# A change to a kernel

A Trainium2 kernel in raw Bass. Each change is traced through the code before it is run; then its result is given, and at the end why.

## The inputs

From the reference program:

~~~python
kernel_name = 'mk_pixart_seq_d1_seqx_r4_915f68'
~~~

The reference program's inputs, by name, type and shape:

~~~text
x: float32 [4, 512, 256]
cond_1024: float32 [4, 256]
ctx_768: float32 [4, 512, 192]
L0_xcond_ln1_w: float32 [256]
L0_xcond_ln1_b: float32 [256]
L0_xcond_g1_w: float32 [256, 256]
L0_xcond_g1_b: float32 [256]
L0_xcond_b1_w: float32 [256, 256]
L0_xcond_b1_b: float32 [256]
L0_xcond_ln2_w: float32 [256]
L0_xcond_ln2_b: float32 [256]
L0_xcond_g2_w: float32 [256, 256]
L0_xcond_g2_b: float32 [256]
L0_xcond_b2_w: float32 [256, 256]
L0_xcond_b2_b: float32 [256]
L0_xcond_sa_wq: float32 [256, 1024]
L0_xcond_sa_wkv: float32 [256, 2048]
L0_xcond_sa_wo: float32 [1024, 256]
L0_xcond_sa_bo: float32 [256]
L0_xcond_ca_lnc_w: float32 [192]
L0_xcond_ca_lnc_b: float32 [192]
L0_xcond_ca_wq: float32 [256, 1024]
L0_xcond_ca_wkv: float32 [192, 2048]
L0_xcond_ca_wo: float32 [1024, 256]
L0_xcond_ca_bo: float32 [256]
L0_xcond_ff_w1: float32 [256, 1024]
L0_xcond_ff_b1: float32 [1024]
L0_xcond_ff_w2: float32 [1024, 256]
L0_xcond_ff_b2: float32 [256]
~~~

## The kernel

This version passes the check below. Parts that the changes do not touch are left out, as marked.

~~~python
import concourse.bass as bass
from concourse import mybir
from contextlib import ExitStack
F32 = mybir.dt.float32
F32R = mybir.dt.float32r
ALU = mybir.AluOpType
ACT = mybir.ActivationFunctionType
AX = mybir.AxisListType
NB = 4
N = 512
TT = N // 128
D = 256
KT = D // 128
DC = 192
CK = DC // KT
DH = 64
H = 16
NP = H // 2
FF = 4 * D
FT = FF // 128
# ... lines 21 to 23 left out
WPACK = WQKV + D
PAIRS = 2 * NP * NB
QUADS = PAIRS // 2
JOBS = 2 * QUADS
# ... lines 28 to 30 left out
def build(nc, x_d, ctx_d, pack_d, cond_d, ada_d, cols_d, ctxln_d, rows_d, w1_d, w2_d, rope_d, out_d):
    stack = ExitStack()
    with stack:
        attention_only = ExitStack()
        def sb(name, shape, dt=F32, where=stack):
            return where.enter_context(nc.sbuf_tensor(name, shape, dt))
        def sem(name):
            return stack.enter_context(nc.semaphore(name))
        x = sb("x", [128, NB, TT, D])
# ... lines 40 to 49 left out
        bias_rows = sb("bias_rows", [128, 3, D])
# ... lines 51 to 56 left out
        z = sb("z", [128, TT, D])
# ... lines 58 to 66 left out
        w_raw = asb("w_raw", [128, 4, 2 * D])
        tmp = asb("tmp", [128, 2, 2, N])
# ... lines 69 to 72 left out
        w_hi = asb("w_hi", [128, 2, 4 * D + 32], F32R)
        w_lo = asb("w_lo", [128, 2, 4 * D + 32], F32R)
        rope = asb("rope", [128, 2, N])
        eo = asb("eo", [128, 2, N])
        v = asb("v", [128, 2, TT, D])
        probs = asb("probs", [128, TT, 2, N])
        acc = asb("acc", [128, 2, 2, N])
        max_rows = asb("max_rows", [128, N], F32R)
        pick = asb("pick", [128, 128], F32R)
        ones = asb("ones", [128, DH])
# ... lines 83 to 90 left out
        w1_hi = sb("w1_hi", [128, KT, FF], F32R)
        w1_lo = sb("w1_lo", [128, KT, FF], F32R)
        w2_hi = sb("w2_hi", [128, FT, D], F32R)
        w2_lo = sb("w2_lo", [128, FT, D], F32R)
        w1_raw = sb("w1_raw", [128, KT, FF])
        w2_raw = sb("w2_raw", [128, FT, D])
# ... lines 97 to 99 left out
        ada_w = probs[:, 0:2, :, :].rearrange("p m k d -> p (m k d)")\
            .rearrange("p (m k d) -> p m k d", m=4, k=KT)
        rope_rows = acc[:, 0, 0, 0:2 * TT * 32].rearrange("p (s t f) -> p s t f", s=2, t=TT)
        y = z.rearrange("p t d -> p (t d)").rearrange("p (r n) -> p r n", r=2)
        raw_qk = lo.bitcast(F32)
        def w_of(tensor, m):
            return tensor[:, m // 2, m % 2 * 2 * D:(m % 2 + 1) * 2 * D]
        def tmp_of(j):
            return probs[:, 2:4, :, :] if j == 1 else tmp
        def eo_of(j):
            return acc[:, 1, :, :] if j == 1 else eo
        ps = stack.enter_context(nc.psum_tensor("ps", [128, 8, N], F32))
        def is_pair(g):
            return 0 <= g < PAIRS
        def is_quad(u):
            return 0 <= u < QUADS
        def is_job(j):
            return 0 <= j < JOBS
        def is_wide(u):
            return QUADS // 2 <= u < QUADS - 1
        def wide_banks(u, part):
            return ((4, 2) if 2 * u - 2 in SWAPPED else (6, 2))[part]
        def v_ps(u, tt):
            if is_wide(u):
                return ps[:, wide_banks(u, tt % 2) + tt // 2, 0:D]
            return ps[:, (3 if u == QUADS - 1 else 5) + tt // 2, tt % 2 * D:(tt % 2 + 1) * D]
        def v_half(u, part):
            if is_wide(u):
                bank = wide_banks(u, part)
                return slice(part, TT, 2), ps[:, bank:bank + 2, 0:D]
            bank = (3 if u == QUADS - 1 else 5) + part
            return slice(2 * part, 2 * part + 2), ps[:, bank, :].rearrange("p (t d) -> p t d", t=2)
        def sum_ps(g):
            return ps[:, {PAIRS - 1: 6, PAIRS - 4: 4}.get(g, 0), :]
        def av_ps(g):
            return ps[:, 5 if g == PAIRS - 3 else 1, :]
        ada_ps = (ps[:, 0, :], ps[:, 1, :])
        last_ps = (ps[:, 7, :], ps[:, 6, :])
        def is_rest(j):
            return j % 2 == 0 and j >= JOBS // 2
        def out_ps(u, r):
            return last_ps[r] if u == QUADS - 1 else ps[:, 5 + r, :]
        def job_bank(j, e):
            if j == 2:
                return (0, 2)[e]
            p = j - 4
            if p in SWAPPED and is_rest(j):
                return 6 + e
# ... lines 148 to 153 stand in the diff
            return ps[:, (6 if n >= LAST - 1 else 2, 7)[r], :]
        def score_ps(i):
            return ps[:, 2 * (i % 2):2 * (i % 2) + 2, :]
        def peak_ps(i):
            return ps[:, 4 + 2 * (i % 2):6 + 2 * (i % 2), :]
        ada_in = sem("ada_in")
        ada2_in = sem("ada2_in")
        cols_in = sem("cols_in")
        ctx_ln_in = sem("ctx_ln_in")
        ctx_ln_kept = sem("ctx_ln_kept")
        rope_in = sem("rope_in")
        rows_in = sem("rows_in")
        x_in = [sem(f"x_in{b}") for b in range(NB)]
# ... lines 167 to 199 left out
        added = sem("added")
        last_added = sem("last_added")
# ... lines 202 to 206 left out
        corrected = sem("corrected")
        inverted = sem("inverted")
        o_ready = sem("o_ready")
        o_high = sem("o_high")
        o_low = sem("o_low")
        o_projected = sem("o_projected")
        o_added = sem("o_added")
        ffw_loaded = sem("ffw_loaded")
        ffw2_loaded = sem("ffw2_loaded")
        ffw_high = sem("ffw_high")
        ffw_split = sem("ffw_split")
        hid_mm = sem("hid_mm")
        hid_ready = sem("hid_ready")
# ... lines 220 to 226 stand in the diff
        order = [(X, b, 0) for b in range(NB)]
        order += [(C, b, 0) for b in range(NB)]
        order += [(X, b, 0) for b in range(NB)]
        order += [(X, b, 1) for b in range(NB)]
        LAST = len(order) - 1
        def norm_of(kind, sublayer, b):
            return NB + b if kind == C else (b, 2 * NB + b, 3 * NB + b)[sublayer]
        norm_at = {NB - 1: (0, 1, 1)}
        for b in range(NB):
            norm_at[norm_of(C, 0, b)] = (5 + 4 * b, 6 + 4 * b, 7 + 4 * b)
            p = QUADS - 5 + 2 * b
            norm_at[norm_of(X, 1, b)] = (p, p + 1, p + 1)
        norm_at[norm_of(X, 2, 0)] = (PAIRS - 5, PAIRS - 4, PAIRS - 4)
        norm_at[norm_of(X, 2, 1)] = (PAIRS - 3, PAIRS - 2, PAIRS - 2)
        norm_at[norm_of(X, 2, 2)] = (PAIRS - 1, None, None)
        stats_in = {at[0]: n for n, at in norm_at.items()}
        rows_in_period = {at[1]: n for n, at in norm_at.items()}
        turned_in = {at[2]: n for n, at in norm_at.items()}
        low_in = {at[2] + 1: n for n, at in norm_at.items() if at[2]}
        bias_in = {at[0] + 3: n for n, at in norm_at.items() if n >= NB and at[1] is not None and order[n][0] == X}
        bias_in.update({13: 0, 16: 1, 21: 2, 23: 3})
        bias_in.pop(PAIRS - 2)
        bias_in[PAIRS - 1] = norm_of(X, 2, 0)
        v_in = {2 * u - 1: u for u in range(QUADS - 1) if 2 * u - 1 not in SWAPPED and 2 * u - 2 not in SWAPPED}
        v_in.update({2 * u - 2: u for u in range(QUADS) if 2 * u - 2 in SWAPPED})
# ... lines 252 to 257 stand in the diff
        place = (1, 0, 2, 3)
        split_in = {}
        for w in range(NP - 1):
            swapped = 8 * w + 6 in SWAPPED
            split_in[8 * w + 3] = (w + 1, 1)
            split_in[8 * w + 4] = (w + 1, 0)
            split_in[8 * w + (5 if swapped else 6)] = (w + 1, 2)
            split_in[8 * w + (10 if swapped and 8 * w + 10 in SWAPPED else 9)] = (w + 1, 3)
        def source(n):
            kind, b, _ = order[n]
            return (x[:, b, :, :], 128) if kind == X else (ctx_in[:, :, :], 128)
        def quad(u):
            w, b = divmod(u, NB)
# ... lines 271 to 273 left out
        def refine_rstd(eng, n):
            eng.wait_ge(ln_guess, 3 * n + 3)
            eng.tensor_tensor(newton[:, :], rstd[:, :], rstd[:, :], ALU.mult).then_inc(ln_newton, 1)
            eng.wait_ge(ln_newton, STEPS * n + 1)
            eng.tensor_tensor(newton[:, :], newton[:, :], var_eps[:, :], ALU.mult).then_inc(ln_newton, 1)
            eng.wait_ge(ln_newton, STEPS * n + 2)
            eng.tensor_scalar(newton[:, :], newton[:, :], -0.5, 1.5, ALU.mult, ALU.add).then_inc(ln_newton, 1)
            eng.wait_ge(ln_newton, STEPS * n + 3)
            eng.tensor_tensor(rstd[:, :], newton[:, :], rstd[:, :], ALU.mult).then_inc(ln_newton, 1)
            eng.wait_ge(ln_newton, STEPS * n + 4)
            eng.tensor_tensor(newton[:, :], mean_var[:, :, 0], rstd[:, :], ALU.mult).then_inc(ln_newton, 1)
            eng.wait_ge(ln_newton, STEPS * n + 5)
            eng.tensor_scalar(centre[:, :], newton[:, :], -1.0, None, ALU.mult).then_inc(ln_newton, 1)
        def norm_split(eng, n, r):
            kind, b, _ = order[n]
            rows = source(n)[1]
            high, low = (xn_hi, xn_lo) if kind == X else (ctx_hi, ctx_lo)
            eng.wait_ge(ln_scaled, 2 * n + r + 1)
            eng.tensor_tensor(low[0:rows, b, r, :], y[0:rows, r, :], high[0:rows, b, r, :], ALU.subtract)\
               .then_inc(ln_split, 1)
        def low_weights(eng, w, m):
            eng.wait_ge(w_high, 4 * w + place[m] + 1)
            if m < 2:
                for kt in range(KT):
                    c = slice(kt * D, (kt + 1) * D)
                    split = eng.tensor_tensor(w_of(w_lo, m)[:, c].rearrange("p (e a f) -> p e a f", e=2, a=4),
                                              w_raw[:, m, c].rearrange("p (a e f) -> p e a f", e=2, a=4),
                                              w_of(w_hi, m)[:, c].rearrange("p (e a f) -> p e a f", e=2, a=4),
                                              ALU.subtract)
                split.then_inc(w_split, 1)
# ... lines 304 to 309 stand in the diff
            def load_weights(w):
                raw = w_raw.rearrange("p m (k a c) -> p m k a c", k=KT, a=2)
                for a in range(2):
                    pack = pack_d[2 * w + a]
                    if w < NP // 2:
                        for kt in range(KT):
                            sp.dma_start(raw[:, 0:3, kt, a, :],
                                         pack[:, kt * QKV:(kt + 1) * QKV].rearrange("p (m c) -> p m c", m=3))\
                              .then_inc(w_loaded, 16)
                    else:
                        sp.dma_start(raw[:, 0, :, a, :], pack[:, 0:KT * 128].rearrange("p (k c) -> p k c", k=KT))\
                          .then_inc(w_loaded, 16)
                        first, second = KT * 128, KT * 128 + 256
                        for rows, kt, src, at in ((slice(0, CK), 0, slice(0, CK), first),
# ... lines 324 to 326 left out
                            sp.dma_start(raw[rows, 1:3, kt, a, :],
                                         pack[src, at:at + 256].rearrange("p (m c) -> p m c", m=2))\
                              .then_inc(w_loaded, 16)
            def load_out_weights(w):
                sp.dma_start(w_raw[:, 3, :].rearrange("p (a c) -> p a c", a=2),
                             pack_d[2 * w:2 * w + 2, :, WQKV:WPACK].rearrange("a p c -> p a c"))\
                  .then_inc(wo_loaded, 16)
            def load_ctx(b):
                sp.dma_start(ctx_in[:, :, :], ctx_d[b].rearrange("(t p) d -> p t d", p=128)).then_inc(ctx_loaded, 16)
            def load_ctx_ln():
                for rows, r, src in ((slice(0, CK), 0, slice(0, CK)), (slice(CK, 128), 0, slice(0, 128 - CK)),
                                     (slice(0, 64), 1, slice(128 - CK, CK)), (slice(64, 128), 1, slice(128 - CK, CK))):
                    sp.dma_start(ctx_ln[rows, r, :, :], ctxln_d[src]).then_inc(ctx_ln_in, 16)
            def land(j):
                u, k = j // 2, 1 - j % 2
                sp.wait_ge(rotated, 2 * j + 2)
                for a in range(2):
                    g = 2 * u + a
                    if g >= 4:
                        sp.wait_ge(scored, 4 * (g - 4) + 4)
                    sp.dma_start(raw_qk[:, g % 4, k, :], eo_of(j)[64 * a:64 * a + 64, :, :]).then_inc(landed[a], 16)
            def land_max(g):
                sp.wait_ge(maxed, 4 * g + 4)
                if g == 0:
                    sp.wait_ge(const_ready, 6)
                else:
                    sp.wait_ge(scored, 4 * (g - 1) + 4)
                for h in range(2):
                    sp.dma_start(max_rows[DH * h:DH * h + 1, :].bitcast(F32), neg_max[:, g % 2, h, :])\
                      .then_inc(max_landed, 16)
            def load_x(b):
                sp.dma_start(x[:, b, :, :], x_d[b].rearrange("(t p) d -> p t d", p=128)).then_inc(x_in[b], 16)
# ... lines 359 to 370 left out
            for p in range(PAIRS):
                if is_pair(p + 1):
                    land_max(p + 1)
                if p % 8 == 1 and p // 8 < NP - 1:
                    w = p // 8
                    sp.wait_ge(w_split, 4 * w + 3)
# ... lines 377 to 379 left out
                if p == 3:
                    load_ctx_ln()
                if p % 8 == 3 and p // 8 < NP - 1:
                    w = p // 8
                    sp.wait_ge(w_split, 4 * w + 4)
                    load_out_weights(w + 1)
                n = rows_in_period.get(p)
                if n is not None and order[n][0] == C and order[n][1] + 1 < NB:
                    sp.wait_ge(ln_rows, TT * (n + 1))
                    load_ctx(order[n][1] + 1)
                if p == PAIRS - 6:
                    sp.wait_ge(w_split, 4 * NP)
                    sp.dma_start(w1_raw[:, :, :], w1_d).then_inc(ffw_loaded, 16)
# ... lines 393 to 404 stand in the diff
            pool.memset(ident[:, :], 0.0).then_inc(const_ready, 1)
            pool.memset(pick[:, :].bitcast(F32), 1.0).then_inc(const_ready, 1)
            pool.memset(max_rows[:, :].bitcast(F32), 0.0).then_inc(const_ready, 1)
            pool.memset(ones[:, :], 1.0).then_inc(const_ready, 1)
            pool.wait_ge(const_ready, 5)
            pool.affine_select(out=ident[:, :], in_=ident[:, :], compare_op=ALU.not_equal, fill=1.0,
                               base=0, pattern=[[-1, 128]], channel_multiplier=1).then_inc(const_ready, 1)
            def add_probs(g, i):
                if i == 1:
                    pool.wait_ge(exped, 4 * g + 2)
                    if g > 1:
                        pool.wait_ge(summed, g - 1)
                    elif g == 0:
                        pool.wait_ge(rope_wide, 2)
                    pool.tensor_tensor(acc[:, g % 2, :, :], probs[:, 0, :, :], probs[:, 1, :, :], ALU.add)\
                        .then_inc(added, 1)
                else:
                    pool.wait_ge(exped, 4 * g + i + 1)
                    pool.wait_ge(added, 3 * g + i - 1)
                    pool.tensor_tensor(acc[:, g % 2, :, :], acc[:, g % 2, :, :], probs[:, i, :, :], ALU.add).then_inc(added, 1)
            def rotate(j):
# ... lines 426 to 429 left out
                    pool.wait_ge(landed[0], 16 * j)
                    pool.wait_ge(landed[1], 16 * j)
                pool.tensor_tensor(eo[:, 0, :], tmp[:, 0, 0, :], tmp[:, 1, 1, :], ALU.subtract).then_inc(rotated, 1)
                pool.tensor_tensor(eo[:, 1, :], tmp[:, 0, 1, :], tmp[:, 1, 0, :], ALU.add).then_inc(rotated, 1)
            def add_bias(n):
                b = order[n][1]
                sublayer = sum(1 for kind, _, _ in order[:n] if kind == X) // NB
                pool.wait_ge(rows_in, 16)
                pool.wait_ge(ln_rows, TT * (n + 1))
                if sublayer == 0:
                    pool.wait_ge(o_added, 2 * (NB + b) + 2)
                pool.tensor_tensor(x[:, b, :, :], x[:, b, :, :],
# ... lines 442 to 448 stand in the diff
                    add_probs(p, 1)
# ... lines 450 to 457 stand in the diff
                    add_bias(bias_in[p])
                if is_job(p + 4):
                    rotate(p + 4)
            norm_split(pool, 0, 0)
            refine_rstd(pool, 1)
            pool.wait_ge(w_split, 2)
            low_weights(pool, 0, 2)
            rotate(0)
            pool.wait_ge(ln_split, 4)
            low_weights(pool, 0, 3)
            refine_rstd(pool, 2)
            rotate(2)
            norm_split(pool, 2, 0)
            norm_split(pool, 2, 1)
            rotate(3)
            pool.wait_ge(qk_high, 2)
            pool.tensor_tensor(lo[:, 1, :, :], raw_qk[:, 1, :, :], hi[:, 1, :, :], ALU.subtract).then_inc(qk_low_1, 1)
# ... lines 475 to 477 left out
            norm_split(pool, LAST - 1, 0)
            norm_split(pool, LAST - 1, 1)
            add_bias(LAST - 1)
            refine_rstd(pool, LAST)
            norm_split(pool, LAST, 0)
            norm_split(pool, LAST, 1)
            add_bias(LAST)
        @block.scalar
        def _(act):
# ... lines 487 to 494 left out
            def guess_rstd(n):
                act.wait_ge(ln_step, STATS * (n + 1))
                act.activation(var_eps[:, :], mean_var[:, :, 1], ACT.Identity, bias=eps[:, :]).then_inc(ln_guess, 1)
                act.activation(rstd[:, :], mean_var[:, :, 1], ACT.Ln, bias=eps[:, :]).then_inc(ln_guess, 1)
                act.wait_ge(ln_guess, 3 * n + 2)
                act.activation(rstd[:, :], rstd[:, :], ACT.Exp, scale=-0.5).then_inc(ln_guess, 1)
# ... lines 501 to 503 left out
            def norm_rows(n):
                src, rows = source(n)
# ... lines 506 to 508 left out
                for tt in range(TT):
                    if order[n][0] == C:
                        act.activation(z[:, tt, DC:D], src[:, tt, 128:DC], ACT.Identity, bias=centre[:, tt:tt + 1],
                                       scale=rstd[:, tt:tt + 1])
                    act.activation(z[:, tt, 0:src.shape[-1]], src[:, tt, :], ACT.Identity, bias=centre[:, tt:tt + 1],
                                   scale=rstd[:, tt:tt + 1]).then_inc(ln_rows, 1)
            def norm(n, r):
                kind, b, ada = order[n]
                rows = source(n)[1]
# ... lines 518 to 523 left out
                high = (xn_hi if kind == X else ctx_hi)[0:rows, b, r, :]
                turned_rows = ln_ps(n, r)[0:rows, :]
                act.activation(y[0:rows, r, :], turned_rows, ACT.Identity, bias=shift, scale=scale)
                act.activation(high, turned_rows, ACT.Identity, bias=shift, scale=scale).then_inc(ln_scaled, 1)
            def split_weights(w, m):
# ... lines 529 to 542 left out
                if m < 2:
                    for kt in range(KT):
                        c = slice(kt * D, (kt + 1) * D)
# ... lines 546 to 550 left out
            def exp(g, i):
                act.wait_ge(scored, 4 * g + i + 1)
                if g > 0:
                    act.wait_ge(averaged, 4 * (g - 1) + i + 1)
                    act.wait_ge(added, 3 * (g - 1) + max(i, 1))
                act.activation(probs[:, i, :, :], score_ps(i), ACT.Exp, scale=SCALE).then_inc(exped, 1)
# ... lines 557 to 578 left out
            def keep_v(u, part):
# ... lines 580 to 582 left out
                tokens, banks = v_half(u, part)
                act.copy(v[:, u % 2, tokens, :], banks).then_inc(v_kept[part], 1)
            def split_ffw(m, c):
                cut = slice(c * N, (c + 1) * N)
                if m == 0:
                    act.wait_ge(v_projected, 2 * QUADS)
                    act.wait_ge(ffw_loaded, 16)
                    high, raw = w1_hi.rearrange("p k f -> p (k f)"), w1_raw.rearrange("p k f -> p (k f)")
                else:
                    act.wait_ge(ffw2_loaded, 16)
                    high, raw = w2_hi.rearrange("p k f -> p (k f)"), w2_raw.rearrange("p k f -> p (k f)")
                act.copy(high[:, cut], raw[:, cut]).then_inc(ffw_high, 1)
            def period(p):
                u = p // 2
                if is_pair(p):
                    for i in range(TT):
# ... lines 599 to 604 stand in the diff
                    keep_ctx_ln()
                rows_first = p in rows_in_period and order[rows_in_period[p]][0] == C
                if rows_first:
                    high_o(p - 1)
                if is_pair(p + 2):
                    high_qk(p + 2)
                if p in split_in:
                    split_weights(*split_in[p])
                if is_pair(p - 1) and not rows_first:
# ... lines 614 to 624 stand in the diff
                if p in v_in:
                    keep_v(v_in[p], 0)
                    keep_v(v_in[p], 1)
                if p == PAIRS - 4:
                    for c in range(4):
                        split_ffw(0, c)
            act.wait_ge(const_ready, 1)
            guess_rstd(0)
            norm_rows(0)
            act.wait_ge(rope_in, 32)
            for s in range(2):
                act.copy(eo[:, s, :].rearrange("p (t h f) -> p t h f", t=TT, h=4),
                         rope_rows[:, s, :, :].unsqueeze(2).broadcast_to([128, TT, 4, 32])).then_inc(rope_wide, 1)
# ... lines 638 to 644 left out
            act.copy(rope[:, :, :], ps[:, 5:7, :]).then_inc(rope_kept, 1)
            guess_rstd(1)
# ... lines 647 to 655 left out
            guess_rstd(2)
# ... lines 657 to 680 left out
            guess_rstd(LAST)
# ... lines 682 to 693 left out
        def _(pe):
            def modulate(m):
                a = m // 2
                pe.wait_ge(*((ada_in, 32), (ada2_in, 16))[a])
                for kt in range(KT):
                    for kc in range(KT):
                        mm = pe.matmul(ada_ps[a][:, (m * KT + kt) * NB:(m * KT + kt + 1) * NB],
                                       ada_w[:, m, kc, kt * 128:(kt + 1) * 128], cond[:, kc, :],
                                       start=(kc == 0), stop=(kc == KT - 1))
                mm.then_inc(ada_mm, 1)
            def turn_rope():
                pe.wait_ge(const_ready, 6)
                pe.wait_ge(rope_wide, 2)
                for s in range(2):
                    for tt in range(TT):
                        mm = pe.transpose(ps[:, 5 + s, tt * 128:(tt + 1) * 128],
                                          eo[:, s, tt * 128:(tt + 1) * 128], ident[:, :])
                mm.then_inc(rope_turned, 1)
# ... lines 712 to 715 left out
            def norm(n, r):
                rows = source(n)[1]
# ... lines 718 to 726 left out
                for tt in range(TT):
                    mm = pe.transpose(out[0:rows, tt * 128:(tt + 1) * 128],
                                      z[:, tt, r * rows:(r + 1) * rows], ident[:, :])
                mm.then_inc(ln_turned, 1)
            def project(j):
# ... lines 732 to 737 left out
                for e in range(2):
                    if j == 1:
                        pe.wait_ge(roped, e + 1)
                    for kt in range(KT if whole else 1):
                        c = slice(kt * 256 + e * 128, kt * 256 + (e + 1) * 128)
                        mm = parts(job_ps(j, e), w_of(w_hi, k)[:, c], w_of(w_lo, k)[:, c], a_hi[:, b, kt, :], a_lo[:, b, kt, :],
                                   kt == 0, whole and kt == KT - 1)
                    if whole:
                        mm.then_inc(projected, 1)
            halves = (slice(0, 64), slice(64, 128))
            def project_rest(j):
                b = quad(j // 2)[1]
                for n, (w_, a_) in enumerate(((w_hi, ctx_hi), (w_hi, ctx_lo), (w_lo, ctx_hi))):
                    for e, half in enumerate(halves):
                        c = slice(256 + e * 128, 256 + (e + 1) * 128)
                        mm = pe.matmul(job_ps(j, e), w_of(w_, 1)[half, c], a_[half, b, 1, :], start=False, stop=(n == 2))
                        if n == 2:
                            mm.then_inc(projected, 1)
            def project_3(e, kt):
# ... lines 757 to 762 left out
                mm = parts(job_ps(3, e), w_of(w_hi, 0)[:, c], w_of(w_lo, 0)[:, c], xn_hi[:, 1, kt, :], xn_lo[:, 1, kt, :],
                           kt == 0, kt == 1)
                if kt == 1:
                    mm.then_inc(projected, 1)
            def project_v(u):
# ... lines 768 to 772 left out
                for tt in (0, 2, 1, 3) if is_wide(u) else range(TT):
                    cut = slice(tt * 128, (tt + 1) * 128)
                    first = is_wide(u) or tt % 2 == 0
                    for kt in range(1 if phase == 1 else KT):
                        c = slice(kt * 256, (kt + 1) * 256)
                        for n, (a_, w_) in enumerate(((a_hi, w_hi), (a_hi, w_lo), (a_lo, w_hi))):
                            mm = pe.matmul(v_ps(u, tt), a_[:, b, kt, cut], w_of(w_, 2)[:, c],
                                           start=first and kt == 0 and n == 0, stop=(phase == 0 and kt == KT - 1 and n == 2),
                                           skip_group_check=True)
                    if phase == 0 and tt % 2 == 1:
                        mm.then_inc(v_projected, 1)
            def project_v_rest(u):
                b = quad(u)[1]
                for t in range(2):
                    for n, (a_, w_) in enumerate(((ctx_hi, w_hi), (ctx_hi, w_lo), (ctx_lo, w_hi))):
                        for r, half in enumerate(halves):
                            cut = slice((2 * r + t) * 128, (2 * r + t + 1) * 128)
                            mm = pe.matmul(v_ps(u, 2 * r + t), a_[half, b, 1, cut], w_of(w_, 2)[half, 256:512],
                                           start=False, stop=(n == 2), skip_group_check=True)
                            if n == 2 and (t == 1 if not is_wide(u) else r == 1):
                                mm.then_inc(v_projected, 1)
            def project_out(u, r):
# ... lines 795 to 799 left out
                for t in range(2):
                    cut = slice((2 * r + t) * 128, (2 * r + t + 1) * 128)
                    for a in range(2):
                        c = slice(a * D, (a + 1) * D)
                        slot = (2 * u + a) % 3
                        mm = parts(out[:, t * D:(t + 1) * D], o_hi[:, slot, cut], o_lo[:, slot, cut],
                                   w_of(w_hi, 3)[:, c], w_of(w_lo, 3)[:, c], a == 0, a == 1)
                mm.then_inc(o_projected, 1)
            def left_in(p, first):
# ... lines 809 to 812 left out
                if p in out_in:
                    for r in range(2):
                        if 5 + r in (first, first + 1):
                            pe.wait_ge(o_added, 2 * out_in[p] + r + 1)
                if p in v_in:
                    u = v_in[p]
                    for part in range(2):
                        if (wide_banks(u, part) == first if is_wide(u) else (3 if u == QUADS - 1 else 5) + part in (first, first + 1)):
                            pe.wait_ge(v_kept[part], u + 1)
            def score(g, kt):
# ... lines 823 to 855 left out
                for h in range(2):
                    mm = pe.matmul(out[:, h, :], k_lo[half[h], cut], q_hi[half[h], :], start=False, stop=True)
                mm.then_inc(scored, 1)
            def peak(g, i):
# ... lines 860 to 877 left out
                else:
                    pe.wait_ge(maxed, 4 * g + i - 1)
                cut = slice(i, N, TT)
                out = peak_ps(i)
                for h in range(2):
                    half = slice(DH * h, DH * h + DH)
                    mm = pe.matmul(out[:, h, :], hi[half, g % 2, 0, cut], hi[half, g % 2, 1, :], start=True, stop=True)
                mm.then_inc(peaked, 1)
            def total(g):
                pe.wait_ge(added, 3 * g + (3 if g < PAIRS - 1 else 1))
                if g == PAIRS - 4:
                    pe.wait_ge(maxed, 4 * (g + 2) + 3)
                elif is_pair(g + 1):
# ... lines 891 to 902 stand in the diff
                if kt == 0:
                    pe.wait_ge(v_kept[0], u + 1)
                    pe.wait_ge(v_kept[1], u + 1)
                    pe.wait_ge(exped, 4 * g + 3)
                elif kt == 3:
                    pe.wait_ge(exped, 4 * g + 4)
                for h in range(2):
                    c = a * 128 + h * DH
                    mm = pe.matmul(av_ps(g)[DH * h:DH * h + DH, :], v[:, u % 2, kt, c:c + DH], probs[:, kt, h, :],
                                   start=(kt == 0), stop=(kt == TT - 1))
                mm.then_inc(averaged, 1)
            def period(p):
                u = p // 2
# ... lines 916 to 920 left out
                if is_pair(p - 1):
                    total(p - 1)
# ... lines 923 to 941 left out
            def warm(count):
                pe.wait_ge(const_ready, 6)
                for _ in range(count):
                    pe.matmul(ps[:, 1, :], pick[:, :], max_rows[:, :], start=True, stop=True)
# ... lines 946 to 972 left out
            def mlp(b):
                pe.wait_ge(ln_split, 2 * (norm_of(X, 2, 0) + b) + 2)
                def hidden(f):
# ... lines 976 to 980 left out
                        pe.wait_ge(o_low, PAIRS - 1)
                    if b == 0 and f == 2:
                        pe.wait_ge(av_kept, PAIRS)
                    if b == 0 and f == 3:
                        pe.wait_ge(ln_scaled, 2 * (LAST - 1))
                    cut = slice(f * 128, (f + 1) * 128)
                    for kt in range(KT):
                        mm = parts(hid_ps(f), w1_hi[:, kt, cut], w1_lo[:, kt, cut],
                                   xn_hi[:, b, kt, :], xn_lo[:, b, kt, :], kt == 0, kt == KT - 1)
                    mm.then_inc(hid_mm, 1)
                def down(f, tokens=range(TT)):
                    if f == 0 and b > 0:
# ... lines 993 to 1016 stand in the diff
                    pe.wait_ge(ffw_split, 2)
                    blocks(0, 1)
                    project_out(QUADS - 1, 0)
                    project_out(QUADS - 1, 1)
                    blocks(1, 3)
                    pe.wait_ge(o_added, 2 * QUADS)
                    norm(LAST - 1, 0)
                    norm(LAST - 1, 1)
                    blocks(3, FT)
                elif b == 1:
                    blocks(0, 3)
                    pe.wait_ge(ln_scaled, 2 * LAST)
                    norm(LAST, 0)
                    norm(LAST, 1)
                    blocks(3, FT)
                elif b < NB - 1:
# ... lines 1033 to 1043 stand in the diff
        def _(dve):
            def gamma(a, kt, beta=0):
                at = ((2 * a + beta) * KT + kt) * NB
                return ada_ps[a][:, at:at + NB]
            def col(j, kt):
                return cols[:, j * KT + kt:j * KT + kt + 1]
            def modulate(a):
                dve.wait_ge(ada_mm, 2 * a + 2)
                dve.wait_ge(cols_in, 16)
                for kt in range(KT):
                    dve.tensor_scalar(ada_g1[:, a, kt, :], gamma(a, kt), col(4 * a + 2, kt), 1.0, ALU.add, ALU.add)\
                       .then_inc(ada_step, 1)
                at = 4 * KT * a + KT
                dve.wait_ge(ada_step, at)
                for kt in range(KT):
                    dve.scalar_tensor_tensor(ada_gb[:, a, kt, :], ada_g1[:, a, kt, :], col(4 * a + 1, kt),
                                             gamma(a, kt, 1), ALU.mult, ALU.add).then_inc(ada_step, 1)
# ... lines 1061 to 1063 left out
                dve.wait_ge(ada_step, at + 2 * KT)
                for kt in range(KT):
                    dve.tensor_scalar(ada_shift[:, a, kt, :], ada_gb[:, a, kt, :], col(4 * a + 3, kt), None, ALU.add)\
                       .then_inc(ada_step, 1)
            def norm_stats(n):
# ... lines 1069 to 1074 left out
                else:
                    sublayer = (n - NB) // NB
                    dve.wait_ge(o_added, 2 * (NB * (NP // 2 * sublayer - 1) + b) + 2)
                for tt in range(TT):
                    dve.bn_stats(stats[:, tt, :], src[:, tt, :]).then_inc(ln_step, 1)
            def norm_means(n):
                dve.wait_ge(ln_step, STATS * n + TT)
                if n > 0:
                    dve.wait_ge(ln_rows, TT * n)
                for tt in range(TT):
                    dve.bn_aggr(mean_var[:, tt, :], stats[:, tt, :]).then_inc(ln_step, 1)
# ... lines 1086 to 1090 left out
            def normalise(g):
# ... lines 1092 to 1095 left out
                dve.scalar_tensor_tensor(o_ps, o_ps, 2.0, inv[:, :], ALU.add, ALU.mult).then_inc(inverted, 1)
# ... lines 1097 to 1099 left out
            def low_o(g):
                dve.wait_ge(o_high, g + 1)
                dve.tensor_tensor(o_lo[:, g % 3, :], sum_ps(g), o_hi[:, g % 3, :], ALU.subtract).then_inc(o_low, 1)
            def low_qk(g):
                dve.wait_ge(qk_high, g + 1)
                dve.tensor_tensor(lo[:, g % 4, :, :], raw_qk[:, g % 4, :, :], hi[:, g % 2, :, :], ALU.subtract)\
# ... lines 1106 to 1113 left out
                                  ALU.mult).then_inc(roped, 1)
            def turn(j):
                dve.wait_ge(roped, 2 * j + 2)
                dve.wait_ge(rotated, 2 * j)
                t = tmp_of(j)
                dve.tensor_tensor(eo_of(j)[:, 0, :], t[:, 0, 0, :], t[:, 1, 1, :], ALU.subtract).then_inc(rotated, 1)
                dve.tensor_tensor(eo_of(j)[:, 1, :], t[:, 0, 1, :], t[:, 1, 0, :], ALU.add).then_inc(rotated, 1)
            def add_out(u, r):
                _, b, phase = quad(u)
                if r == 0 and u >= 2 * NB:
                    dve.wait_ge(biased, NB * phase + b + 1)
                dve.wait_ge(o_projected, 2 * u + r + 1)
                rows = x[:, b, 2 * r:2 * r + 2, :]
# ... lines 1127 to 1158 stand in the diff
                    rotate(p + 4, 0)
                    rotate(p + 4, 1)
                if is_pair(p + 2) and p in stats_in:
                    low_qk(p + 2)
# ... lines 1163 to 1170 stand in the diff
            modulate(0)
            low_weights(dve, 0, 1)
            norm_stats(1)
            norm_split(dve, 0, 1)
            norm_means(1)
            low_weights(dve, 0, 0)
            rotate(0, 0)
            rotate(0, 1)
            rotate(1, 0)
            rotate(1, 1)
            turn(1)
            norm_split(dve, 1, 0)
            norm_split(dve, 1, 1)
# ... lines 1184 to 1186 left out
            norm_means(2)
            for i in range(TT):
                peak(0, i)
            low_qk(0)
            modulate(1)
            rotate(3, 0)
            rotate(3, 1)
            for p in range(PAIRS):
                period(p)
            def split_hid(b, f):
                dve.wait_ge(hid_ready, 8 * b + f + 1)
                if f >= 4:
                    dve.wait_ge(y_step, 8 * b + f - 3)
                dve.tensor_copy(hid_hi[:, f % 4, :], hid_ps(f)).then_inc(hid_rounded, 1)
                dve.wait_ge(hid_rounded, 8 * b + f + 1)
                dve.tensor_tensor(hid_lo[:, f % 4, :], hid_ps(f), hid_hi[:, f % 4, :], ALU.subtract)\
# ... lines 1203 to 1216 stand in the diff
            split_hid(0, 1)
            split_hid(0, 2)
            add_out(QUADS - 1, 0)
            add_out(QUADS - 1, 1)
            split_hid(0, 3)
            norm_stats(LAST)
            norm_means(LAST)
            for f in range(4, FT):
                split_hid(0, f)
            add_y(0)
            for b in range(1, NB):
                for f in range(FT):
                    split_hid(b, f)
# ... lines 1230 to 1235 left out
    both = np.stack([np.concatenate([cos, cos], 1), np.concatenate([-sin, sin], 1)])
    both = both.reshape(2, TT, 128, 1, DH).transpose(2, 0, 1, 3, 4)
    factor = np.array([DH ** -0.5] * 2 + [1.0] * 2, np.float32).reshape(1, 1, 1, 4, 1)
    return np.ascontiguousarray(both * factor, np.float32)
def kernel(**inputs):
# ... lines 1241 to 1286 left out
    out = nc.dram_tensor("out", (NB, N, D), F32, kind="ExternalOutput").ap()
    build(nc, *args, out)
    return run_bass_kernel_spmd(nc, [arrays], core_ids=[0]).results[0]["out"]
~~~

## The check

Each version is built for the chip and then run in the instruction-level simulator with its race detector on. The run must end, and the outputs must be finite and agree with the reference within bounds. A version can fail by a data race, a semaphore race, a deadlock, NaN or inf, wrong values, a read of memory that it has not written, or a refusal by the build. The simulator fills memory that was never written with NaN and refuses most reads of bytes that still belong to an earlier tile.

## Change 1, to the kernel above

~~~diff
--- before.py
+++ after.py
@@ -148,6 +148,8 @@
             return (4 if p >= QUADS - 1 and p % 2 == 1 and p not in SWAPPED else 3) + e
         def job_ps(j, e):
             return ps[:, job_bank(j, e), :]
+        def y_at(b, tt):
+            return (6, 0) if b == NB - 1 and tt == TT - 1 else (4 + tt // 2, tt % 2 * D)
         def hid_ps(f):
             return ps[:, (f + 3) % 4, :]
         def ln_ps(n, r):
@@ -220,7 +222,7 @@
         hid_rounded = sem("hid_rounded")
         hid_split = sem("hid_split")
         y_step = sem("y_step")
-        y_half = sem("y_half")
+        y_part = sem("y_part")
         y_added = sem("y_added")
         stored = sem("stored")
         X, C = 0, 1
@@ -252,6 +254,7 @@
         v_in[PAIRS - 4] = QUADS - 1
         out_in = {2 * u + 2: u for u in range(QUADS - 1) if 2 * u + 2 not in SWAPPED}
         out_in.update({2 * u + 3: u for u in range(QUADS) if 2 * u + 3 in SWAPPED})
+        last_parts = (range(2), range(2, 3), range(3, TT))
         STATS = 2 * TT
         STEPS = 6
         ADA_STEPS = 4 * KT
@@ -304,6 +307,10 @@
             else:
                 eng.tensor_tensor(w_of(w_lo, m), w_raw[:, m, :], w_of(w_hi, m), ALU.subtract)\
                    .then_inc(w_split, 1)
+        def low_ffw(eng, m):
+            eng.wait_ge(ffw_high, 4 * m + 4)
+            high, low, raw = ((w1_hi, w1_lo, w1_raw), (w2_hi, w2_lo, w2_raw))[m]
+            eng.tensor_tensor(low[:, :, :], raw[:, :, :], high[:, :, :], ALU.subtract).then_inc(ffw_split, 1)
         block = stack.enter_context(nc.Block())
         @block.sync
         def _(sp):
@@ -393,12 +400,16 @@
                 if p == PAIRS - 4:
                     sp.wait_ge(rotated, 2 * JOBS)
                     sp.dma_start(w2_raw[:, :, :], w2_d).then_inc(ffw2_loaded, 16)
-            for b in range(NB):
+            for b in range(NB - 1):
                 for r in range(2):
                     sp.wait_ge(y_added, 2 * b + r + 1)
                     sp.dma_start(out_d[b, 256 * r:256 * r + 256].rearrange("(t p) d -> p t d", p=128),
                                  x[:, b, 2 * r:2 * r + 2, :]).then_inc(stored, 16)
-            sp.wait_ge(stored, 32 * NB)
+            for i, tokens in enumerate(last_parts):
+                sp.wait_ge(y_added, 2 * (NB - 1) + i + 1)
+                sp.dma_start(out_d[NB - 1, 128 * tokens.start:128 * tokens.stop].rearrange("(t p) d -> p t d", p=128),
+                             x[:, NB - 1, tokens.start:tokens.stop, :]).then_inc(stored, 16)
+            sp.wait_ge(stored, 16 * (2 * (NB - 1) + len(last_parts)))
         @block.gpsimd
         def _(pool):
             pool.memset(eps[:, :], EPS).then_inc(const_ready, 1)
@@ -442,7 +453,7 @@
                                    bias_rows[:, sublayer, :].unsqueeze(1).broadcast_to([128, TT, D]),
                                    ALU.add).then_inc(biased, 1)
             def period(p):
-                if p in low_in:
+                if p in low_in and p != PAIRS - 1:
                     norm_split(pool, low_in[p], 0)
                     norm_split(pool, low_in[p], 1)
                 if is_pair(p):
@@ -450,8 +461,13 @@
                     if p < PAIRS - 1:
                         add_probs(p, 2)
                         add_probs(p, 3)
+                if p == PAIRS - 1:
+                    low_ffw(pool, 1)
                 if p in stats_in:
                     refine_rstd(pool, stats_in[p])
+                if p in low_in and p == PAIRS - 1:
+                    norm_split(pool, low_in[p], 0)
+                    norm_split(pool, low_in[p], 1)
                 if p in split_in:
                     low_weights(pool, *split_in[p])
                 if p in bias_in:
@@ -599,6 +615,10 @@
                         exp(p, i)
                 if is_pair(p - 1):
                     guess_inverse(p - 1)
+                if p == PAIRS - 1:
+                    for c in range(4):
+                        split_ffw(1, c)
+                    guess_rstd(stats_in[p])
                 if p in rows_in_period:
                     norm_rows(rows_in_period[p])
                 if p == 5:
@@ -614,11 +634,8 @@
                     high_o(p - 1)
                 if is_pair(p):
                     keep_av(p)
-                if p in stats_in:
+                if p in stats_in and p != PAIRS - 1:
                     guess_rstd(stats_in[p])
-                if p == PAIRS - 2:
-                    for c in range(4):
-                        split_ffw(1, c)
                 if p in turned_in:
                     norm(turned_in[p], 0)
                     norm(turned_in[p], 1)
@@ -891,12 +908,10 @@
                     pe.wait_ge(exped, 4 * (g + 1) + 3)
                 else:
                     pe.wait_ge(o_added, 2 * (QUADS - 1))
-                    pe.wait_ge(last_added, 1)
+                    pe.wait_ge(last_added, 2)
                 for h in range(2):
                     out = sum_ps(g)[DH * h:DH * h + DH, :]
-                    mm = pe.matmul(out, ones[:, :], acc[:, g % 2, h, :], start=True, stop=g < PAIRS - 1)
-                    if g == PAIRS - 1:
-                        mm = pe.matmul(out, ones[:, :], tmp[:, 0, h, :], start=False, stop=True)
+                    mm = pe.matmul(out, ones[:, :], acc[:, g % 2, h, :], start=True, stop=True)
                 mm.then_inc(summed, 1)
             def average(g, kt):
                 u, a = divmod(g, 2)
@@ -993,24 +1008,23 @@
                         pe.wait_ge(y_added, 2 * b)
                     pe.wait_ge(hid_split, 8 * b + f + 1)
                     for tt in tokens:
-                        out = ps[:, 4 + tt // 2, tt % 2 * D:(tt % 2 + 1) * D]
+                        bank, at = y_at(b, tt)
+                        out = ps[:, bank, at:at + D]
                         cut = slice(tt * 128, (tt + 1) * 128)
                         high, low = hid_hi[:, f % 4, cut], hid_lo[:, f % 4, cut]
                         for n, (a, c) in enumerate(((high, w2_hi), (high, w2_lo), (low, w2_hi))):
-                            mm = pe.matmul(out, a, c[:, f, :], start=(f == 0 and n == 0 and tt % 2 == 0),
+                            mm = pe.matmul(out, a, c[:, f, :], start=(f == 0 and n == 0 and at == 0),
                                            stop=(f == FT - 1 and n == 2), skip_group_check=True)
                     if len(tokens) == TT:
                         mm.then_inc(y_step, 1)
                     elif f == FT - 1:
-                        mm.then_inc(y_half, 1)
+                        mm.then_inc(y_part, 1)
                 def blocks(first, last):
                     for f in range(first, last):
                         if f + 3 < FT:
                             hidden(f + 3)
                         down(f)
                 hidden(0)
-                if b == 0:
-                    total(PAIRS - 1)
                 hidden(1)
                 hidden(2)
                 if b == 0:
@@ -1033,11 +1047,11 @@
                     blocks(0, FT)
                 else:
                     blocks(0, FT - 3)
-                    for tokens in (range(2), range(2, TT)):
+                    for tokens in last_parts:
                         for f in range(FT - 3, FT):
                             down(f, tokens)
+            total(PAIRS - 1)
             pe.wait_ge(ffw_split, 1)
-            pe.wait_ge(o_added, 2 * (QUADS - 1))
             for b in range(NB):
                 mlp(b)
         @block.vector
@@ -1127,32 +1141,33 @@
                 out = out_ps(u, r)
                 dve.tensor_tensor(rows, out.rearrange("p (t d) -> p t d", d=D), rows, ALU.add)\
                    .then_inc(o_added, 1)
-            def split_ffw(m):
-                dve.wait_ge(ffw_high, 4 * m + 4)
-                high, low, raw = ((w1_hi, w1_lo, w1_raw), (w2_hi, w2_lo, w2_raw))[m]
-                dve.tensor_tensor(low[:, :, :], raw[:, :, :], high[:, :, :], ALU.subtract).then_inc(ffw_split, 1)
             def add_last_probs():
+                a = (PAIRS - 1) % 2
                 dve.wait_ge(exped, 4 * PAIRS)
-                dve.tensor_tensor(tmp[:, 0, :, :], probs[:, 2, :, :], probs[:, 3, :, :], ALU.add).then_inc(last_added, 1)
+                dve.tensor_tensor(eo[:, :, :], probs[:, 2, :, :], probs[:, 3, :, :], ALU.add).then_inc(last_added, 1)
+                dve.wait_ge(last_added, 1)
+                dve.wait_ge(added, 3 * (PAIRS - 1) + 1)
+                dve.tensor_tensor(acc[:, a, :, :], acc[:, a, :, :], eo[:, :, :], ALU.add).then_inc(last_added, 1)
             def period(p):
                 u = p // 2
                 if is_pair(p + 1):
                     for i in range(TT):
                         peak(p + 1, i)
-                if p == PAIRS - 3:
+                if p in (PAIRS - 3, PAIRS - 1):
                     norm_stats(stats_in[p])
+                if p == PAIRS - 1:
+                    norm_means(stats_in[p])
+                    add_last_probs()
                 if is_pair(p - 1):
                     normalise(p - 1)
-                if p == PAIRS - 1:
-                    add_last_probs()
-                if p in stats_in:
+                if p in stats_in and p != PAIRS - 1:
                     if p != PAIRS - 3:
                         norm_stats(stats_in[p])
                     norm_means(stats_in[p])
                 if is_pair(p - 1):
                     low_o(p - 1)
                 if p == PAIRS - 2:
-                    split_ffw(0)
+                    low_ffw(dve, 0)
                 if is_pair(p + 2) and p not in stats_in:
                     low_qk(p + 2)
                 if is_job(p + 4):
@@ -1163,8 +1178,6 @@
                 if p in out_in:
                     add_out(out_in[p], 0)
                     add_out(out_in[p], 1)
-                if p == PAIRS - 2:
-                    split_ffw(1)
             norm_stats(0)
             norm_means(0)
             refine_rstd(dve, 0)
@@ -1203,14 +1216,15 @@
                    .then_inc(hid_split, 1)
             def add_y(b):
                 dve.wait_ge(biased, 2 * NB + b + 1)
-                for r in range(2):
+                for i, tokens in enumerate(last_parts if b == NB - 1 else (range(2), range(2, TT))):
                     if b < NB - 1:
                         dve.wait_ge(y_step, 8 * b + 8)
                     else:
-                        dve.wait_ge(y_half, r + 1)
-                    rows = x[:, b, 2 * r:2 * r + 2, :]
-                    dve.tensor_tensor(rows, ps[:, 4 + r, :].rearrange("p (t d) -> p t d", d=D), rows, ALU.add)\
-                       .then_inc(y_added, 1)
+                        dve.wait_ge(y_part, i + 1)
+                    rows = x[:, b, tokens.start:tokens.stop, :]
+                    bank, at = y_at(b, tokens.start)
+                    dve.tensor_tensor(rows, ps[:, bank, at:at + len(tokens) * D].rearrange("p (t d) -> p t d", d=D), rows,
+                                      ALU.add).then_inc(y_added, 1)
             normalise(PAIRS - 1)
             split_hid(0, 0)
             low_o(PAIRS - 1)
~~~

### Trace

1. The hunks in order.
 - `y_at` puts image 3, tile 3 in bank 6. Other tiles keep banks 4 and 5.
 - `y_half` becomes `y_part`, and `last_parts` is tokens 0-1, 2, 3.
 - `low_ffw(eng, m)` writes `w1_lo` or `w2_lo` and increments `ffw_split`.
 - SP stores image 3 in three DMAs, with a new final count.
 - Pool in period 63 runs `low_ffw(pool, 1)`, then the refine, then the moved `norm_split`.
 - ScalarE moves `split_ffw(1, c)` and `guess_rstd` to early in period 63.
 - `total(63)` waits `last_added` 2, uses one matmul per head, and moves ahead of `mlp`.
 - `down` uses `y_at`.
 - The separate `o_added` wait goes.
 - VectorE adds the last probabilities into `acc` through `eo`, and reorders period 63.
 - `add_y` follows `last_parts`.

2. Constants: NP = 8, NB = 4, so PAIRS = 64, QUADS = 32, JOBS = 64, LAST = 15. `stats_in` has 59:12, 61:13, 63:14. `low_in[63]` is 13.

3. Stores. Images 0 to 2 give `y_added` 1 to 6. Image 3 gives 7, 8, 9, and SP waits 6+i+1 = 7, 8, 9. The last wait is 16*(6+3) = 144, which is nine DMAs at 16. DRAM rows are 0-255, 256-383 and 384-511. Shapes match `x[:, 3, 0:2]`, `2:3`, `3:4`.

4. PSUM of the last image. Does VectorE read a bank PE still writes? After `blocks(0, 5)`, PE runs f = 5, 6, 7 for tokens 0-1 (bank 4), then token 2 (bank 5), then token 3 (bank 6). VectorE reads banks 4, 5, 6 after `y_part` 1, 2, 3. Each bank is finished before it is read. `hid_ps` uses banks 0 to 3 only.

5. Flags there. With `at == 0`, tiles 0, 2 and 3 start at f = 0, n = 0, and tile 1 shares bank 4 without a start after tile 0 cleared it. Tile 3 clears bank 6. The last earlier user of bank 6 is `ln_ps(15, 0)`, read by ScalarE. `mlp(3)` waits `ln_split` 32, which follows `ln_scaled` 32. The bank is free.

6. Slot reuse of `hid_hi`. `split_hid(3, 7)` waits `y_step` 24+7-3 = 28. `blocks(0, 5)` reaches 29. No hang.

7. `eo` as scratch. Could a landing DMA of job 63 still read it? `low_qk(63)` on VectorE, in period 61, waits `qk_high` 64, whose copy reads the landed `raw_qk`. The wait inside `high_qk` is left out, but that copy consumes the landed data. Period 63 is later on VectorE.

8. `acc[:, 1]`. Pool writes it in `add_probs(63, 1)` after `summed` 62. VectorE waits `added >= 190`, which is that increment, and `last_added` 1 for its own `eo` write. PE waits `added` 190 and `last_added` 2. Every write is ordered before the matmul, and the sum is the same four terms.

9. Hang test of period 63. VectorE's `norm_stats(14)` needs `o_added` 2*(28+2)+2 = 62, from its own `add_out(30)` in period 62. `norm_means(14)` needs `ln_rows` 56, from ScalarE in period 62. `add_last_probs` needs `exped` 256 and the Pool's `added` 190, neither behind a later VectorE result in the printed lines. ScalarE's early `guess_rstd(14)` needs `ln_step` only, supplied before `normalise(62)`. Pool waits `ffw_high` 8, which ScalarE gives before that guess. Then the refine and `norm_split(13)` follow. No cycle appears.

10. `total(63)` waits `o_added` 62, so it comes after `add_out(30)` and frees bank 6. `hidden(0)` now comes after `total`, on bank 3, and still follows an `o_added` 62 wait. The removed explicit wait is covered.

11. `ffw_split`. Formerly both increments came from VectorE: m = 0, then m = 1. Now VectorE gives m = 0 in period 62 and Pool gives m = 1 in period 63. The waits are `pe.wait_ge(ffw_split, 1)`, meant for `w1_lo`, and `pe.wait_ge(ffw_split, 2)`. Can Pool's increment be the first?

12. Pool's `low_ffw` waits only `ffw_high` 8. ScalarE increments that after its own splits, whose waits are `ffw2_loaded` 16 and, before them, the exps of pair 63 and `guess_inverse(62)`. Those need VectorE's `peak(63)` and `normalise(61)`, and both stand before `low_ffw(dve, 0)` in VectorE's period 62. Pool's earlier `add_probs(63, 1)` waits `exped` 254 and `summed` 62. No printed wait makes Pool follow VectorE's m = 0 increment. PE's hidden lines for periods 62 and 63 could add one, but `left_in` guards banks 5 and 6 while scores use 0 to 3, so none is evident.

13. Does the data suffer? PE passed `o_added` 62 in `total(63)`, and `add_out(30)` stands after `low_ffw(dve, 0)` on VectorE. Its queue is strict FIFO by the Trainium skill's PSUM page, so `w1_lo` is in practice written. The value 1 can nevertheless be reached by either engine's increment, so the wait on 1 is ambiguous by itself. Elsewhere some increments shared between engines carry an ordering wait, such as `pool.wait_ge(w_split, 2)` before Pool's `low_weights(pool, 0, 2)`, and `last_added` is kept apart from `added`. Here nothing of the kind is printed.

14. The weights' second wait, 2, needs both increments and is unambiguous. `w2_raw`, `w2_hi` and `w2_lo` are SBUF, legal for Pool.

15. Weighing: PSUM banks, counts, scratch and queues close. The open place is `ffw_split`, incremented by VectorE and Pool with no order between them, while PE waits for 1. Data stays right through `o_added`, so wrong values are unlikely. The forecast is a semaphore race report, with some chance that the `o_added` chain or an unprinted wait lets it pass.

Verdict before the run: it fails with a semaphore race (chance of passing: 42 in 100).

### Result

The version passed the check. It also gave the right result on a Trainium2 chip.

## Why change 1 passed

A near version failed with a data race:

~~~text
PsumBankConflict: PSUM bank conflict (core 0): DVE READ(ps) and the earlier PE WRITE(ps) both use PSUM bank 5, partitions 0-31, and nothing orders them: the earlier instruction is PE instruction #6248 and engine DVE is only synchronized with PE instructions through #6239.
Prior Instruction I-12473 :  PE Matmult out=[dt.float32@ps_set+2816:[[4096, 128], [1, 256]]] in=[dt.float32r@w2_hi_set+1792:[[2048, 128], [1, 256]], dt.float32r@hid_lo_set+1920:[[2048, 128], [1, 128]]] start_tensor_calc=False stop_tensor_calc=True tile_size=(128, 128) tile_position=(0, 0)  update:S[y_part]++1
[cut]
~~~

From that version to this one:

~~~diff
--- before.py
+++ after.py
@@ -149,4 +149,6 @@
         def job_ps(j, e):
             return ps[:, job_bank(j, e), :]
+        def y_at(b, tt):
+            return (6, 0) if b == NB - 1 and tt == TT - 1 else (4 + tt // 2, tt % 2 * D)
         def hid_ps(f):
             return ps[:, (f + 3) % 4, :]
@@ -1007,9 +1009,10 @@
                     pe.wait_ge(hid_split, 8 * b + f + 1)
                     for tt in tokens:
-                        out = ps[:, 4 + tt // 2, tt % 2 * D:(tt % 2 + 1) * D]
+                        bank, at = y_at(b, tt)
+                        out = ps[:, bank, at:at + D]
                         cut = slice(tt * 128, (tt + 1) * 128)
                         high, low = hid_hi[:, f % 4, cut], hid_lo[:, f % 4, cut]
                         for n, (a, c) in enumerate(((high, w2_hi), (high, w2_lo), (low, w2_hi))):
-                            mm = pe.matmul(out, a, c[:, f, :], start=(f == 0 and n == 0 and tt % 2 == 0),
+                            mm = pe.matmul(out, a, c[:, f, :], start=(f == 0 and n == 0 and at == 0),
                                            stop=(f == FT - 1 and n == 2), skip_group_check=True)
                     if len(tokens) == TT:
@@ -1220,6 +1223,6 @@
                         dve.wait_ge(y_part, i + 1)
                     rows = x[:, b, tokens.start:tokens.stop, :]
-                    r, at = tokens.start // 2, tokens.start % 2 * D
-                    dve.tensor_tensor(rows, ps[:, 4 + r, at:at + len(tokens) * D].rearrange("p (t d) -> p t d", d=D), rows,
+                    bank, at = y_at(b, tokens.start)
+                    dve.tensor_tensor(rows, ps[:, bank, at:at + len(tokens) * D].rearrange("p (t d) -> p t d", d=D), rows,
                                       ALU.add).then_inc(y_added, 1)
             normalise(PAIRS - 1)
~~~

The easiest place to break is VectorE reading one finished part of image 3 while PE still writes the next. `last_parts` splits tiles 2 and 3, and by `4 + tt // 2` both lie in bank 5. `y_at` returns `(6, 0)` for tile 3 of the last image, so `add_y` reads bank 4, then 5, then 6, and PE is finished with each when its `y_part` count arrives. `start=(f == 0 and n == 0 and at == 0)` clears bank 6 for tile 3.

The near version kept tile 3 in bank 5. Its message names the PE write at `ps_set+2816`, which is 5*512+256, columns of tile 3, with `w2_hi_set+1792` (f = 7) and `update:S[y_part]++1`. The DVE read is the add of tile 2, which waits only for `y_part` 2: #6239 lies nine matmuls before #6248, and PE issues nine for tile 3 (three values of f, three products each) after the increment that ends tile 2. The columns are disjoint but the bank is one. The Trainium skill's PSUM page states the rule: two engines may not touch one bank and quadrant at once, at different addresses too.

Bank 6 is free: its earlier readers are covered by `pe.wait_ge(o_added, 2 * QUADS)` in `mlp(0)` and, for norms 14 and 15, by the `ln_split` 32 wait of `mlp(3)`.

The trace in hindsight. Steps 4 and 5 close the bank hazard correctly. Step 13 and the weighing went wrong. Step 13 says "the wait on 1 is ambiguous by itself", though the same step had found what makes it safe. PE runs `total(PAIRS - 1)`, with `pe.wait_ge(o_added, 2 * (QUADS - 1))` = 62, before `pe.wait_ge(ffw_split, 1)`. The 62nd increment comes from `add_out(30)`, which follows `low_ffw(dve, 0)` on VectorE's in-order queue. So the VectorE increment is already in when PE reaches the wait, and Pool's increment cannot let PE pass early. Step 11 asked whether Pool can be first; that order does not matter, since the wait for 2 needs both.

The trace took a convention seen elsewhere, a wait between increments of two engines, for a rule, and let it outweigh its own finding that this wait cannot pass before `w1_lo` is written. How the checker itself classed this pair is inferred from the pass. The counts in steps 3, 6 and 9 hold on recount.

To carry over. When a change splits one PSUM hand-off into smaller parts, check that parts read before the others finish lie in different banks, not merely in different columns. When two engines increment one semaphore, check whether the waiter is already ordered after the increment it needs before calling the wait ambiguous.
